# A change to a kernel

A Trainium2 kernel in raw Bass. Each change is traced through the code before it is run; then its result is given, and at the end why.

## The inputs

From the reference program:

~~~python
kernel_name = 'mk_audio_tower_d1_tok_audfeat4096_r4_b67b80'
~~~

The reference program's inputs, by name, type and shape:

~~~text
x: float32 [32, 256, 256]
L0_tok_W_proj: float32 [1024, 1024]
L0_tok_b_proj: float32 [1024]
L0_tok_ln_g: float32 [1024]
L0_tok_ln_b: float32 [1024]
L0_tok_W_wgen: float32 [1024, 40]
L0_tok_b_wgen: float32 [40]
L0_tok_W_ff: float32 [1024, 1024]
L0_tok_b_ff: float32 [1024]
L0_attn_w_qkv: float32 [1536, 1024]
L0_attn_b_qkv: float32 [1536]
L0_attn_w_o: float32 [1024, 512]
L0_attn_b_o: float32 [1024]
L0_ffn_up: float32 [16, 64, 256]
L0_ffn_down: float32 [16, 256, 64]
L0_ffn_perm: int32 [1024]
~~~

## The kernel

This version passes the check below. Parts that the changes do not touch are left out, as marked.

~~~python
import concourse.bass as bass
from concourse import mybir
from contextlib import ExitStack
BATCH, FRAMES, CHANNELS, STRIDE = 32, 256, 256, 4
SEQ = FRAMES // STRIDE
D = CHANNELS * STRIDE
TOKENS = BATCH * SEQ
P = 128
KB = D // P
N = 512
CH = TOKENS // N
TILES = N // P
TAPS, CONV_HEADS = 5, 8
LOGITS = TAPS * CONV_HEADS
# ... lines 15 to 17 left out
FF_HEADS, FF_IN, FF_MID = 16, 64, 256
FFB = 2 * FF_MID // P
# ... lines 20 to 25 left out
UNITS = TILES * CONV_HEADS
def audio_tower(nc, x_t, w_proj, w_ff, w_gen, w_qkv_t, w_o_t, up, down, vecs, perm, *outs):
# ... lines 28 to 33 left out
    stat_s = nc.dram_tensor("stat_s", [2 * CH, 2, N], F32, kind="Internal").ap()
    band_s = nc.dram_tensor("band_s", [UNITS * BAND], F32, kind="Internal").ap()
    ctx = ExitStack()
    with ctx:
        base = (nc.sbuf_base + 63) // 64 * 64
        def place(name, shape, dt, at):
            return nc.alloc_sbuf_tensor_at(name, shape, dt, offset=base + at)
        def sem(name):
            return ctx.enter_context(nc.semaphore(name))
        KIB = 1024
        R1, R2, CONST = 0, 64 * KIB, 128 * KIB
        STAGE = CONST + 7 * KIB
        LNT = STAGE + 8 * KIB
        E = LNT + 10 * KIB
# ... lines 48 to 65 left out
        stage = place("stage", [P, 4, N], F32, STAGE)
# ... lines 67 to 110 left out
        xc_l = place("xc_l", [P, KB, N], F32R, E + 16 * KIB)
        qk = place("qk", [P, 2, N], F32, E + 32 * KIB)
        pr = place("pr", [P, 2, N], F32, E + 40 * KIB)
        pt = place("pt", [P, 2, N], F32, E + 44 * KIB)
        vo = place("vo", [P, N], F32, E + 52 * KIB)
        wo_h = place("wo_h", [P, PAIRS, D], F32R, R2)
        wo_l = place("wo_l", [P, PAIRS, D], F32R, R2 + 16 * KIB)
        vs_h = place("vs_h", [P, PAIRS, N], F32R, R1)
        vs_l = place("vs_l", [P, PAIRS, N], F32R, R1 + 8 * KIB)
        vs = place("vs", [P, PAIRS, N], F32, E + 16 * KIB)
        vs0 = place("vs0", [P, PAIRS, N], F32, LNT)
# ... lines 122 to 129 stand in the diff
        hg = place("hg", [P, 2 * KB, N], F32, R2 + 16 * KIB)
# ... lines 131 to 138 stand in the diff
        masks_ok = sem("masks_ok")
        stage_ld = [sem(f"stage_ld{i}") for i in range(4)]
        w_hi = sem("w_hi")
        w_lo_v = sem("w_lo_v")
        w_lo_g = sem("w_lo_g")
        wg_ok = sem("wg_ok")
        zero_ok, band_zeroed = sem("zero_ok"), sem("band_zeroed")
        a_ld = [sem(f"a_ld{k}") for k in range(KB)]
        a_hi, a_lo, a_used, a_mm, a_ev = (sem(s) for s in ("a_hi", "a_lo", "a_used", "a_mm", "a_ev"))
        a_st = [sem(f"a_st{g}") for g in range(2)]
        ln_pool, ln_mean, ln_d, ln_sq, ln_var, ln_std, ln_rstd = (
            sem(s) for s in ("ln_pool", "ln_mean", "ln_d", "ln_sq", "ln_var", "ln_std", "ln_rstd"))
        st_copied, mean_st, rstd_st = sem("st_copied"), sem("mean_st"), sem("rstd_st")
        b_ld, y_cent = sem("b_ld"), sem("y_cent")
        y_scaled, y_b, yr_hi, yr_lo, yr_used, lg_ev, lgt_mm = (
            sem(s) for s in ("y_scaled", "y_b", "yr_hi", "yr_lo", "yr_used", "lg_ev", "lgt_mm"))
        sm5, exp5, skewed = (sem(s) for s in ("sm5", "exp5", "skewed"))
        band_ld = [sem(f"band_ld{i}") for i in range(2)]
        yt_mm, at_mm, yt_ev, ar_ev = (
            sem(s) for s in ("yt_mm", "at_mm", "yt_ev", "ar_ev"))
        cv_mm, cv_hi, cv_lo, ff_mm, ff_ev, ff_add = (
            sem(s) for s in ("cv_mm", "cv_hi", "cv_lo", "ff_mm", "ff_ev", "ff_add"))
        res_ld = [sem(f"res_ld{i}") for i in range(2)]
        fo_st = [sem(f"fo_st{i}") for i in range(4)]
        c_ld, xc_sc, xc_hi, xc_lo, xc_used = (sem(s) for s in ("c_ld", "xc_sc", "xc_hi", "xc_lo", "xc_used"))
        v_mm, v_ev, qk_mm, q_ev, k_ev = (
            sem(s) for s in ("v_mm", "v_ev", "qk_mm", "q_ev", "k_ev"))
        s_mm, s_masked, s_max, s_sub, s_exp, s_sum, s_rec, s_norm = (
            sem(s) for s in ("s_mm", "s_masked", "s_max", "s_sub", "s_exp", "s_sum", "s_rec", "s_norm"))
        pt_mm, pt0_ev, pt1_ev, pv_mm, vo_ev, vo_st = (
            sem(s) for s in ("pt_mm", "pt0_ev", "pt1_ev", "pv_mm", "vo_ev", "vo_st"))
        vs_ld, vs_hi, vs_lo, vs_used, o_mm, o_ev = (
# ... lines 171 to 180 stand in the diff
                    e.wait_ge(s, c * per + k)
            else:
                e.wait_ge(s, c * per + k)
        def chunks(e, first, last, body):
            body(first)
            if last - first > 1:
                with e.Fori(first + 1, last) as c:
                    body(c)
# ... lines 189 to 193 left out
        def weight_units():
            units = []
# ... lines 196 to 199 left out
            for half in range(2):
                for k in range(KB):
                    cols = slice(half * N, half * N + N)
                    units.append((w_ff[k * P:(k + 1) * P, cols], wf_h[:, k, cols], wf_l[:, k, cols], "g"))
            for k in range(KB):
                units.append((w_qkv_t[k * P:(k + 1) * P, 2 * PART:3 * PART], wv_h[:, k, :], wv_l[:, k, :], "v"))
            for k in range(KB):
                for col, h, l, who in ((0, wq_h, wq_l, "g" if k < 4 else "v"), (1, wk_h, wk_l, "v")):
                    units.append((w_qkv_t[k * P:(k + 1) * P, col * PART:(col + 1) * PART],
                                  h[:, k, :], l[:, k, :], who))
            for half in range(2):
                for k in range(PAIRS):
                    cols = slice(half * N, half * N + N)
# ... lines 213 to 220 stand in the diff
            return units
        units = weight_units()
        U_PROJ, U_FF, U_V, U_QK, U_O, U_DN, U_UP, U_END = 0, 16, 32, 40, 56, 64, 68, 72
        lo_before = [[sum(1 for u in units[:n] if u[3] == who) for n in range(len(units) + 1)] for who in "vg"]
# ... lines 225 to 229 left out
        def unit_load(e, u):
# ... lines 231 to 233 left out
            src = units[u][0]
            if U_DN <= u < U_UP:
                for i in range(4):
                    e.dma_start(stage[:, u % 4, i * P:(i + 1) * P].rearrange("p (b d) -> p b d", b=2),
                                src[:, i]).then_inc(stage_ld[u % 4], 16)
            else:
                dst = stage[:, u % 4, :]
                if u >= U_UP:
                    for i in range(2):
                        for s in range(2):
                            e.dma_start(stage[64 * s:64 * s + 64, u % 4, i * FF_MID:(i + 1) * FF_MID],
                                        up[4 * (u - U_UP) + 2 * i + s]).then_inc(stage_ld[u % 4], 16)
                else:
                    e.dma_start(dst, src).then_inc(stage_ld[u % 4], 16)
        def slot_count(u):
            return sum(16 * (4 if v >= U_DN else 1) for v in range(u % 4, u + 1, 4))
        def unit_views(u):
            st = stage[:, u % 4, :]
            if u < U_DN:
# ... lines 253 to 276 stand in the diff
            pe.matmul(o, wh, xh, start=start, stop=False)
            pe.matmul(o, wh, xl, start=False, stop=False)
            return pe.matmul(o, wl, xh, start=False, stop=stop)
        def ln_sum_pool(g, L, blk):
            g.tensor_tensor(acc[:, :], blk(0), blk(1), ALU.add).then_inc(ln_pool, 1)
            for k in range(2, KB):
                since(g, ln_pool, L, 14, k - 1)
                g.tensor_tensor(acc[:, :], acc[:, :], blk(k), ALU.add).then_inc(ln_pool, 1)
# ... lines 285 to 288 left out
        def ln_center_dve(v, L, k, src, dst):
            if k == 0:
                since(v, ln_mean, L, 1, 1)
            v.tensor_tensor(dst, src, bank[LN_BANK][:, :], ALU.subtract).then_inc(ln_d, 1)
# ... lines 293 to 299 left out
        def ln_var_add(g, L, k):
            since(g, ln_sq, L, 8, k + 1)
            if k > 1:
                since(g, ln_pool, L, 14, 7 + k - 1)
            t = squares(L)
            g.tensor_tensor(vacc[:, :], t[:, 0, :] if k == 1 else vacc[:, :], t[:, k % 2, :],
                            ALU.add).then_inc(ln_pool, 1)
# ... lines 307 to 325 left out
        def stat_copy_act(act, L, S):
            since(act, mean_st, S - 1, 16, 16)
            since(act, ln_d, L - 1, 8, 8)
            since(act, ln_mean, L, 1, 1)
            act.activation(mean_t[:, :], bank[LN_BANK][:, :], ACT.Copy).then_inc(st_copied, 1)
# ... lines 331 to 336 left out
        def stat_square_act(act, L, k):
            since(act, ln_d, L, 8, k + 1)
            act.activation(sq[:, k % 2, :], sq[:, k % 2, :], ACT.Square).then_inc(ln_sq, 1)
        def stat_mean_pe(pe, L):
            since(pe, ln_pool, L, 14, 7)
            pe.matmul(bank[LN_BANK][:, :], mean_w[:, :], acc[:, :], start=True, stop=True).then_inc(ln_mean, 1)
        def stat_var_pe(pe, L, S, b=LN_BANK):
            since(pe, ln_pool, L, 14, 14)
            since(pe, st_copied, S, 1, 1)
            for t in range(TILES):
                tokens = vacc[:, :].rearrange("q (p t) -> q t p", t=TILES)[:, t, :]
                mm = pe.matmul(bank[b][:, t:t + 1], tokens, mean_w[:, 0:1],
                               start=True, stop=True)
            mm.then_inc(ln_var, 1)
        def stat_std_act(act, L, b=LN_BANK):
            since(act, ln_var, L, 1, 1)
            S = L - CH if isinstance(L, int) and L >= 2 * CH else L
            since(act, rstd_st, S - 1, 16, 16)
            act.activation(rstd4[:, :], bank[b][:, 0:TILES], ACT.Sqrt, bias=eps[:, 0:1]).then_inc(ln_std, 1)
        def stat_recip_dve(v, L):
            since(v, ln_std, L, 1, 1)
            v.reciprocal(rstd4[:, :], rstd4[:, :]).then_inc(ln_rstd, 1)
        block = ctx.enter_context(nc.Block())
        @block.sync
        def _(sp):
# ... lines 362 to 388 left out
            def b_load(n):
# ... lines 390 to 399 left out
                dst = db0 if n == 0 else db
# ... lines 401 to 403 left out
            def band_skew(n):
# ... lines 405 to 409 left out
                dst = band_s.rearrange("(u n) -> u n", u=UNITS)[:, 0:P * (P + 1)]
                dst = dst.rearrange("u (t n) -> t u n", t=P)[:, :, 0:TAPS]
                sp.dma_start(dst, wk5[:, :, :]).then_inc(skewed, 16)
            def band_load(n):
# ... lines 414 to 418 left out
                src = band_s.rearrange("(u n) -> u n", u=UNITS)[:, TAPS - 1:TAPS - 1 + P * P]
                src = src.rearrange("u (p n) -> p u n", p=P)
                dst = band0 if n == 0 else band
                for i in range(2):
                    part = slice(i * UNITS // 2, (i + 1) * UNITS // 2)
# ... lines 424 to 506 left out
            for c in range(CH):
# ... lines 508 to 511 left out
                for m in range(PAIRS):
# ... lines 513 to 515 left out
                    if c + 1 == CH and m == 0:
                        for u in range(U_O + 4, U_DN):
                            unit_load(sp, u)
                    if c + 1 == CH and m == 1:
                            h2_load(0)
                            for u in range(U_DN, U_UP):
                                unit_load(sp, u)
            vs_load(1)
            h2_load(1)
            for u in range(U_UP, U_END):
                unit_load(sp, u)
# ... lines 527 to 536 stand in the diff
                if c > 0:
                    stat_store(CH + c - 1, 0)
                for g in range(2):
                    sp.wait_ge(o_ev, 8 * c + 4 * g + 4)
                    sp.dma_start(h2_s[c][g * 4 * P:(g + 1) * 4 * P, :].rearrange("(k p) n -> p k n", p=P),
                                 h2[c % 2][:, 4 * g:4 * g + 4, :]).then_inc(o_st[c % 2][g], 16)
                if c > 0 and c + 1 < CH:
                    h2_load(c + 1)
                if c > 0:
                    stat_store(CH + c - 1, 1)
# ... lines 547 to 557 stand in the diff
                g.memset(t[:, :], value).then_inc(masks_ok, 1)
            g.wait_ge(masks_ok, 7)
            g.affine_select(out=ident[:, :], in_=ident[:, :], compare_op=ALU.not_equal, fill=1.0, base=0,
                            pattern=[[-1, P]], channel_multiplier=1).then_inc(masks_ok, 1)
            for s in range(P // SEQ):
                part = slice(s * SEQ, (s + 1) * SEQ)
                g.wait_ge(masks_ok, 8 + 3 * s)
                g.affine_select(out=valid[part, :], in_=valid[part, :], compare_op=ALU.is_ge, fill=0.0,
                                base=1 - TAPS, pattern=[[1, TAPS]], channel_multiplier=1).then_inc(masks_ok, 1)
                g.wait_ge(masks_ok, 9 + 3 * s)
                g.affine_select(out=maskf[part, part], in_=maskf[part, part], compare_op=ALU.is_gt, fill=0.0,
                                base=0, pattern=[[1, SEQ]], channel_multiplier=-1).then_inc(masks_ok, 1)
                g.wait_ge(masks_ok, 10 + 3 * s)
                g.memset(negs[part, part], MASKED).then_inc(masks_ok, 1)
            g.wait_ge(masks_ok, 14)
            g.tensor_copy(masked[:, :], maskf[:, :]).then_inc(masks_ok, 1)
            for part in range(2):
                g.wait_ge(masks_ok, 15 + part)
                g.affine_select(out=fold[:, :], in_=fold[:, :], compare_op=ALU.not_equal, fill=1.0,
                                base=-part * LOGITS, pattern=[[-1, LOGITS]], channel_multiplier=1).then_inc(masks_ok, 1)
# ... lines 578 to 589 left out
            for k in range(1, KB):
                g.wait_ge(ln_sq, 8 * (CH - 1) + k + 1)
                g.wait_ge(ln_pool, 14 * (CH - 1) + 7 + k - 1)
                g.tensor_tensor(vacc[:, :], d3[:, 0, :] if k == 1 else vacc[:, :], d3[:, k, :],
                                ALU.add).then_inc(ln_pool, 1)
# ... lines 595 to 597 left out
            def b_add(c, m):
                since(g, ff_ev, c, 8, m + 1)
                since(g, res_ld[m % 2], c, 64, 16 * (m // 2 + 1))
                g.tensor_tensor(fo[m % 4][:, :], fo[m % 4][:, :], res[:, m % 2, :], ALU.add).then_inc(ff_add, 1)
# ... lines 602 to 615 left out
            for u in range(U_V, U_O):
                if units[u][3] == "g":
                    unit_lo(g, u)
            with g.Fori(1, CH) as n:
                c_sum(n)
                ln_var_pool(g, n + CH)
                since(g, ln_rstd, n + CH, 1, 1)
                for k in range(KB):
                    g.tensor_tensor(dc[:, k, :], dc[:, k, :], rstd[:, :], ALU.mult).then_inc(xc_sc, 1)
            g.wait_ge(v_mm, 4 * CH)
# ... lines 626 to 634 stand in the diff
                for k in range(1, SUM_SPLIT):
                    g.wait_ge(o_ev, 8 * c + k + 1)
                    stat_sum_pool(g, 2 * CH + c, k, lambda i: h2[c % 2][:, i, :])
            def gather(n, ks=range(KB)):
                for half in range(2):
# ... lines 640 to 688 stand in the diff
            def a_high(c, k):
                since(act, a_ld[k], c, 16, 16)
                released(act, c - 1, k, KB, a_used, a_mm)
                act.activation(xa_h[:, k, :], xs[:, k, :], ACT.Copy).then_inc(a_hi, 1)
# ... lines 693 to 698 left out
            act.activation(wg[:, :, 0, :], wg_raw[:, :, :], ACT.Copy).then_inc(wg_ok, 1)
# ... lines 700 to 724 left out
            def y_base(n, k):
# ... lines 726 to 728 left out
                src, dst = (db0, yb0) if isinstance(n, int) and n == 0 else (db, yb)
                act.activation(dst[:, k, :], src[:, k, :], ACT.Identity,
                               bias=vec[:, LN_B + k:LN_B + k + 1]).then_inc(y_b, 1)
            def y_high(n, k):
                since(act, yr_used, n, 8, k - 1)
                src = db0 if isinstance(n, int) and n == 0 else db
# ... lines 735 to 804 left out
            def b_step(c, ahead):
                first = isinstance(c, int) and c == 0
# ... lines 807 to 868 left out
            def vs_high(c, ks):
                for k in ks:
                    since(act, vs_ld, c, 16, 16)
                    released(act, c - 1, k, PAIRS, vs_used, o_mm)
                    src = vs0 if c == 0 else vs
                    act.activation(vs_h[:, k, :], src[:, k, :], ACT.Copy).then_inc(vs_hi, 1)
# ... lines 875 to 878 left out
            def c_step(c, ahead):
# ... lines 880 to 906 left out
                if not ahead:
                    for u in range(U_O + 4, U_DN):
                        unit_hi(act, u)
                c_pt(c, 2, PT_BANK if ahead else PT_LAST[0])
                c_softmax_exp(c, 3)
                if ahead:
# ... lines 913 to 919 stand in the diff
                if not ahead:
                    c_vals(c, 3)
            chunks(act, 0, CH - 1, lambda c: c_step(c, True))
            c_step(CH - 1, False)
            def xd_high(n, k):
                since(act, xd_sc, n, 8, k + 1)
                since(act, up_mm, n - 1, 32, 4 * k + 4)
                act.activation(xd_h[:, k, :], dd[:, k, :], ACT.Copy).then_inc(xd_hi, 1)
            for c in range(CH):
                if c > 0:
                    L = 2 * CH + c - 1
# ... lines 931 to 937 left out
                else:
                    for half in range(2):
                        act.wait_ge(o_st[0][half], 16 * (CH // 2))
                    xd_high(0, 0)
                    xd_high(0, 1)
                if c > 0:
                    stat_std_act(act, L, VAR_BANK)
                if c + 1 < CH:
                    vs_high(c + 1, [PAIRS - 1])
                if c == 1:
                    for u in range(U_UP, U_END):
# ... lines 949 to 977 stand in the diff
                since(v, a_hi, c, 8, k + 1)
                v.tensor_tensor(xa_l[:, k, :], xs[:, k, :], xa_h[:, k, :].bitcast(F32),
                                ALU.subtract).then_inc(a_lo, 1)
            for k in range(KB):
# ... lines 982 to 986 left out
            v.tensor_tensor(wg[:, :, 1, :], wg_raw[:, :, :], wg[:, :, 0, :].bitcast(F32), ALU.subtract).then_inc(wg_ok, 1)
# ... lines 988 to 997 left out
            def y_center(n, k):
# ... lines 999 to 1001 left out
                v.tensor_tensor(t[:, k, :], t[:, k, :], mt[:, :], ALU.subtract).then_inc(y_cent, 1)
            def y_scale(n, k):
                since(v, y_cent, n, 8, k + 1)
                t = db0 if isinstance(n, int) and n == 0 else db
                v.scalar_tensor_tensor(out=t[:, k, :], in0=t[:, k, :], scalar=vec[:, LN_G + k:LN_G + k + 1],
                                       in1=rt[:, :], op0=ALU.mult, op1=ALU.mult).then_inc(y_scaled, 1)
# ... lines 1008 to 1012 left out
            def y_low(n, k):
                since(v, y_b, n, 8, k + 1)
                since(v, yr_hi, n, 8, k + 1)
                src = yb0 if isinstance(n, int) and n == 0 else yb
                v.tensor_tensor(yr_l[:, k % 2, :], src[:, k, :], yr_h[:, k % 2, :].bitcast(F32),
                                ALU.subtract).then_inc(yr_lo, 1)
            def gates(n):
                since(v, lgt_mm, n, 1, 1)
                since(v, skewed, n - 1, 16, 16)
                per = [P, UNITS, TAPS]
# ... lines 1023 to 1106 left out
            def c_softmax_in(c, m):
                for j in range(2):
                    i = 2 * m + j + 1
                    S = bank[4 + j]
# ... lines 1111 to 1148 left out
            def o_low(c, ks):
                for k in ks:
                    since(v, vs_hi, c, 4, k + 1)
                    src = vs0 if c == 0 else vs
# ... lines 1153 to 1185 left out
            def o_evac(c, ms):
                for m in ms:
                    v.wait_ge(o_ld[c % 2][m // 4], 16 * (c // 2 + 1))
                    v.wait_ge(o_mm, 8 * c + m + 1)
                    v.scalar_tensor_tensor(out=h2[c % 2][:, m, :], in0=bank[m][:, :],
                                           scalar=vec[:, B_O + m:B_O + m + 1], in1=h2[c % 2][:, m, :],
                                           op0=ALU.add, op1=ALU.add).then_inc(o_ev, 1)
            def o_sum(c):
                for m in range(SUM_SPLIT, KB):
                    v.wait_ge(o_ev, 8 * c + m + 1)
                    v.wait_ge(ln_pool, 14 * (2 * CH + c) + m - 1)
                    v.tensor_tensor(acc[:, :], acc[:, :], h2[c % 2][:, m, :], ALU.add).then_inc(ln_pool, 1)
            def o_center(c, ks):
                for k in ks:
# ... lines 1200 to 1226 stand in the diff
                if c > 0:
                    o_center(c - 1, range(4))
                o_evac(c, A_GROUPS[0])
                for k in range(4, KB) if c > 0 else ():
                    o_center(c - 1, [k])
                    if c == CH - 1:
                        d_prep(0, [k - 4])
# ... lines 1234 to 1236 left out
                if c == CH - 1:
                    xd_low(0, 0)
                    xd_low(0, 1)
                o_evac(c, A_GROUPS[2])
                if c + 1 < CH:
                    o_low(c + 1, [PAIRS - 1])
                o_sum(c)
# ... lines 1244 to 1284 stand in the diff
            def a_group(c, g, k):
                ms = A_GROUPS[g]
                if k == 0:
                    since(pe, a_ev, c - 1, 8, ms[-1] + 1)
                    if g == 2 and isinstance(c, int) and c == CH - 1:
                        pe.wait_ge(st_copied, c)
                    elif g == 2:
# ... lines 1292 to 1296 left out
                for m in ms:
                    cols = slice(m * P, (m + 1) * P)
                    mm = split3(pe, bank[m][:, :], (wp_h[:, k, cols], wp_l[:, k, cols]),
                                (xa_h[:, k, :], xa_l[:, k, :]), k == 0, k == KB - 1)
                    if k == KB - 1:
                        mm.then_inc(a_mm, 1)
                if g == 2 and k < KB - 1:
                    mm.then_inc(a_used, 1)
# ... lines 1305 to 1320 left out
            def gate_block(n, k):
# ... lines 1322 to 1327 left out
                for whole in (True, False) if k == 0 else (False, True):
                    if whole:
                        mm = pe.matmul(bank[7][0:2 * LOGITS, :], wg[:, k, :, :], yr_h[:, k % 2, :],
                                       start=k == 0, stop=k == KB - 1)
                    else:
                        mm = pe.matmul(bank[7][0:LOGITS, :], wg[:, k, 0, :], yr_l[:, k % 2, :],
                                       start=False, stop=False)
                mm.then_inc(yr_used, 1)
            def gate_turn(n):
                for t in range(TILES):
                    mm = pe.matmul(bank[gate_turn_bank(n)][:, t * LOGITS:(t + 1) * LOGITS],
                                   lg[:, t * P:(t + 1) * P], fold[0:2 * LOGITS, :], start=True, stop=True)
                mm.then_inc(lgt_mm, 1)
            def turn(n, h):
                first = isinstance(n, int) and n == 0
# ... lines 1343 to 1353 left out
                for t in range(TILES):
                    mm = pe.transpose(bank[YT_BANK + h % 2][:, t * P:(t + 1) * P], y[:, h, t * P:(t + 1) * P],
# ... lines 1356 to 1361 left out
                for t in range(TILES):
                    mm = pe.transpose(bank[AT_BANK + h % 2][:, t * P:(t + 1) * P], b[:, h * TILES + t, :],
                                      ident[:, :])
                mm.then_inc(at_mm, 1)
            def conv(n, h):
# ... lines 1367 to 1372 left out
                for t in range(TILES):
                    cols = slice(t * P, (t + 1) * P)
                    mm = pe.matmul(bank[CV_BANK + h % 2][:, cols], yt[:, h % 2, cols], ar[:, h % 2, cols],
                                   start=True, stop=True)
                mm.then_inc(cv_mm, 1)
            def ff_group(c, g, k):
# ... lines 1379 to 1383 left out
                for m in ms:
                    cols = slice(m * P, (m + 1) * P)
                    mm = split3(pe, bank[m][:, :], (wf_h[:, k, cols], wf_l[:, k, cols]),
# ... lines 1387 to 1389 left out
            def b_step(c, ahead):
                first = isinstance(c, int) and c == 0
# ... lines 1392 to 1450 left out
            def c_values(c, ts, beside=None):
# ... lines 1452 to 1459 left out
                for k in range(KB):
# ... lines 1461 to 1465 left out
                    for t in ts:
                        cols = slice(t * P, (t + 1) * P)
                        mm = split3(pe, bank[t][:, :], (xc_h[:, k, cols], xc_l[:, k, cols]),
# ... lines 1469 to 1471 left out
            def c_qk(c, m, beside=None):
                first = isinstance(c, int) and c == 0
# ... lines 1474 to 1479 left out
                for k in range(KB):
# ... lines 1481 to 1484 left out
                    for i, (wh, wl) in enumerate(((wq_h, wq_l), (wk_h, wk_l))):
                        mm = split3(pe, bank[i][:, :], (wh[:, k, cols], wl[:, k, cols]),
# ... lines 1487 to 1493 left out
            def c_scores(c, m):
# ... lines 1495 to 1498 left out
                for t in range(TILES):
                    cols = slice(t * P, (t + 1) * P)
                    for j, r in enumerate(heads):
                        mm = pe.matmul(bank[4 + j][:, cols], qk[r, 0, cols], qk[r, 1, cols], start=True, stop=True)
                        if t == TILES - 1:
                            mm.then_inc(s_mm, 1)
            def c_turn(c, m, banks=PT_BANK):
                for j in range(2):
# ... lines 1507 to 1510 left out
                    for t in range(TILES):
                        cols = slice(t * P, (t + 1) * P)
                        mm = pe.transpose(bank[banks[j]][:, cols], pr[:, j, cols], ident[:, :])
                    mm.then_inc(pt_mm, 1)
            def c_mix(c, m, js=(0, 1)):
                for j in js:
# ... lines 1517 to 1519 left out
                    for t in range(TILES):
                        cols = slice(t * P, (t + 1) * P)
                        mm = pe.matmul(bank[7][:, cols], vv[:, t, m * P:(m + 1) * P], pt[:, j, cols],
# ... lines 1523 to 1555 left out
            def o_group(c, g, k):
# ... lines 1557 to 1567 left out
                for m in ms:
                    cols = slice(m * P, (m + 1) * P)
                    mm = split3(pe, bank[m][:, :], (wo_h[:, k, cols], wo_l[:, k, cols]),
# ... lines 1571 to 1573 left out
                if g == 2 and k < PAIRS - 1:
                    mm.then_inc(vs_used, 1)
# ... lines 1576 to 1602 left out
            def ff_up(c, a, blk):
                if blk == 0:
                    since(pe, xd_lo, c, 8, a + 1)
                since(pe, gelu_ok, c, 32, 4 * a + 2 * blk - 2)
                cols = slice(blk * P, (blk + 1) * P)
                halves = [slice(FF_IN * j, FF_IN * (j + 1)) for j in range(2)]
                passes = ((up_h, xd_h), (up_h, xd_l), (up_l, xd_h))
                for n, (w, x) in enumerate(passes):
                    for j, r in enumerate(halves):
                        mm = pe.matmul(bank[2 * blk + j][:, :], w[r, a, cols], x[r, a, :],
# ... lines 1613 to 1638 stand in the diff
                if blk == VAR_BANK // 2:
# ... lines 1640 to 1647 stand in the diff
TURN_AFTER = [6, 8]
# ... lines 1649 to 1658 stand in the diff
    return 0 if isinstance(n, int) and n == 0 else 7
def kernel(**inputs):
    import numpy as np
    import concourse.bacc as bacc
# ... lines 1663 to 1682 left out
    for name, v in arrays.items():
        v = np.ascontiguousarray(v)
        given[name] = v
        args.append(nc.dram_tensor(name, v.shape, mybir.dt.from_np(v.dtype), kind="ExternalInput").ap())
    for c in range(CH):
        args.append(nc.dram_tensor(f"out_{c}", (D, N), mybir.dt.float32, kind="ExternalOutput").ap())
# ... lines 1689 to 1692 left out
~~~

## The check

Each version is built for the chip and then run in the instruction-level simulator with its race detector on. The run must end, and the outputs must be finite and agree with the reference within bounds. A version can fail by a data race, a semaphore race, a deadlock, NaN or inf, wrong values, a read of memory that it has not written, or a refusal by the build. The simulator fills memory that was never written with NaN and refuses most reads of bytes that still belong to an earlier tile.

## Change 1, to the kernel above

~~~diff
--- before.py
+++ after.py
@@ -122,8 +122,10 @@
         h2 = [place(f"h2_{i}", [P, KB, N], F32, E + 32 * i * KIB) for i in range(2)]
         up_h = place("up_h", [P, KB, FF_MID], F32R, R1 + 16 * KIB)
         up_l = place("up_l", [P, KB, FF_MID], F32R, R1 + 24 * KIB)
-        dn_h = place("dn_h", [P, KB * FFB, P], F32R, R1 + 32 * KIB)
-        dn_l = place("dn_l", [P, KB * FFB, P], F32R, R1 + 48 * KIB)
+        at = R1 + 32 * KIB
+        dn_h = place("dn_h", [P, KB * 2 * len(SPLIT), P], F32R, at) if SPLIT else None
+        dn_l = place("dn_l", [P, KB * 2 * len(SPLIT), P], F32R, at + 8 * KIB * len(SPLIT)) if SPLIT else None
+        dn_f = place("dn_f", [P, KB * 2 * len(PLAIN), P], F32, at + 16 * KIB * len(SPLIT)) if PLAIN else None
         gt = place("gt", [P, FFB, N], F32, R2)
         g_h = place("g_h", [P, FFB, N], F32R, R2 + 8 * KIB)
         g_l = place("g_l", [P, FFB, N], F32R, R1)
@@ -131,8 +133,8 @@
         dd = place("dd", [P, KB, N], F32, R2 + 48 * KIB)
         xd_h = place("xd_h", [P, KB, N], F32R, E)
         xd_l = place("xd_l", [P, KB, N], F32R, E + 16 * KIB)
-        mtd = place("mtd", [P, N], F32, E + 48 * KIB)
-        rtd = place("rtd", [P, N], F32, E + 50 * KIB)
+        mtd = [place(f"mtd{i}", [P, N], F32, at) for i, at in enumerate((E + 48 * KIB, R1 + 8 * KIB))]
+        rtd = [place(f"rtd{i}", [P, N], F32, at) for i, at in enumerate((E + 50 * KIB, R1 + 10 * KIB))]
         bank = [ctx.enter_context(nc.psum_tensor(f"bank{i}", [P, N], F32)) for i in range(8)]
         LN_BANK = 6
         const_ld = sem("const_ld")
@@ -171,10 +173,11 @@
             sem(s) for s in ("vs_ld", "vs_hi", "vs_lo", "vs_used", "o_mm", "o_ev"))
         o_ld = [[sem(f"o_ld{i}{g}") for g in range(2)] for i in range(2)]
         o_st = [[sem(f"o_st{i}{g}") for g in range(2)] for i in range(2)]
-        d_ld, d_cent = sem("d_ld"), sem("d_cent")
-        g_ld, xd_sc, xd_hi, xd_lo = (sem(s) for s in ("g_ld", "xd_sc", "xd_hi", "xd_lo"))
-        up_mm, gelu_ok, g_hi, g_lo, g_used, d_ev, d_st, dn_zero = (
-            sem(s) for s in ("up_mm", "gelu_ok", "g_hi", "g_lo", "g_used", "d_ev", "d_st", "dn_zero"))
+        d_ld, d_cent = [sem(f"d_ld{i}") for i in range(2)], sem("d_cent")
+        xd_sc, xd_hi, xd_lo = (sem(s) for s in ("xd_sc", "xd_hi", "xd_lo"))
+        g_ld, d_st = [sem(f"g_ld{k}") for k in range(KB)], [sem(f"d_st{k}") for k in range(KB)]
+        up_mm, gelu_ok, g_hi, g_lo, g_used, d_ev, dn_zero = (
+            sem(s) for s in ("up_mm", "gelu_ok", "g_hi", "g_lo", "g_used", "d_ev", "dn_zero"))
         def since(e, s, c, per, k):
             if isinstance(c, int):
                 if c * per + k > 0:
@@ -213,8 +216,7 @@
                     units.append((w_o_t[k * P:(k + 1) * P, cols], wo_h[:, k, cols], wo_l[:, k, cols], "g"))
             for head in range(0, FF_HEADS, 4):
                 src = down[head:head + 4].rearrange("h (b p) d -> p h b d", p=P)
-                sl = slice(2 * head, 2 * head + 8)
-                units.append((src, dn_h[:, sl, :], dn_l[:, sl, :], "g"))
+                units.append((src, None, None, "g"))
             for k in range(0, KB, 2):
                 src = up[2 * k:2 * k + 4].rearrange("(a s) d m -> (s d) a m", s=2)
                 units.append((src, up_h[:, k:k + 2, :], up_l[:, k:k + 2, :], "g"))
@@ -253,24 +255,28 @@
                 return [(st, units[u][1], units[u][2])]
             if u >= U_UP:
                 return [(st.rearrange("p (a m) -> p a m", a=2), units[u][1], units[u][2])]
-            v4 = st.rearrange("p (a s b d) -> p a s b d", a=2, s=2, b=2)
-            out_views = []
-            for s in range(2):
-                h, l = (t.rearrange("p (a s b) (c d) -> p a s b c d", a=2, s=2, c=2)[:, :, s, :, s, :]
-                        for t in (units[u][1], units[u][2]))
-                out_views.append((v4[:, :, s], h, l))
-            return out_views
+            return [(dn_stage(u, s), dn_part(dn_h, SPLIT, u, s), dn_part(dn_l, SPLIT, u, s)) for s in SPLIT]
+        def dn_stage(u, s):
+            return stage[:, u % 4, :].rearrange("p (a s b d) -> p a s b d", a=2, s=2, b=2)[:, :, s]
+        def dn_part(t, kinds, u, s):
+            per = 4 * len(kinds)
+            part = t[:, per * (u - U_DN):per * (u - U_DN + 1), :]
+            return part.rearrange("p (a s b) (c d) -> p a s b c d", a=2, b=2, c=2)[:, :, kinds.index(s), :, s, :]
         def unit_hi(act, u):
             act.wait_ge(stage_ld[u % 4], slot_count(u))
-            for i, (st, h, _) in enumerate(unit_views(u)):
+            for st, h, _ in unit_views(u):
                 ins = act.activation(h, st, ACT.Copy)
+            if U_DN <= u < U_UP and not SPLIT:
+                ins = act.activation(dn_part(dn_f, PLAIN, u, 0), dn_stage(u, 0), ACT.Copy)
             ins.then_inc(w_hi, 1)
         def unit_lo(e, u):
             e.wait_ge(w_hi, u + 1)
             e.wait_ge(stage_ld[u % 4], slot_count(u))
             s = w_lo_v if units[u][3] == "v" else w_lo_g
-            for i, (st, h, l) in enumerate(unit_views(u)):
+            for st, h, l in unit_views(u):
                 ins = e.tensor_tensor(l, st, h.bitcast(F32), ALU.subtract)
+            if U_DN <= u < U_UP and 1 in PLAIN:
+                ins = e.tensor_copy(dn_part(dn_f, PLAIN, u, 1), dn_stage(u, 1))
             ins.then_inc(s, 1)
         def split3(pe, o, w_hl, x_hl, start, stop):
             (wh, wl), (xh, xl) = w_hl, x_hl
@@ -527,10 +533,12 @@
             def d_stat_load(n):
                 sp.wait_ge(mean_st, 16 * (CH + n + 1))
                 sp.wait_ge(rstd_st, 16 * (CH + n + 1))
-                if n > 0:
-                    sp.wait_ge(xd_sc, 8 * n)
-                sp.dma_start(mtd[:, :], stat_s[CH + n, 0].partition_broadcast(P)).then_inc(d_ld, 16)
-                sp.dma_start(rtd[:, :], stat_s[CH + n, 1].partition_broadcast(P)).then_inc(d_ld, 16)
+                if n == 1:
+                    sp.wait_ge(o_mm, 8 * CH)
+                if n >= 2:
+                    sp.wait_ge(xd_sc, 8 * (n - 1))
+                sp.dma_start(mtd[n % 2][:, :], stat_s[CH + n, 0].partition_broadcast(P)).then_inc(d_ld[n % 2], 16)
+                sp.dma_start(rtd[n % 2][:, :], stat_s[CH + n, 1].partition_broadcast(P)).then_inc(d_ld[n % 2], 16)
             for c in range(CH):
                 if 1 <= c < CH - 1:
                     vs_load(c + 1)
@@ -547,11 +555,12 @@
                 if c == 1:
                     d_stat_load(0)
             d_stat_load(1)
+            d_stat_load(2)
             stat_store(2 * CH - 1, 0)
             stat_store(2 * CH - 1, 1)
-            for n in range(2, CH):
-                d_stat_load(n)
-            sp.wait_ge(d_st, 16 * KB * CH)
+            d_stat_load(3)
+            for k in range(KB):
+                sp.wait_ge(d_st[k], 16 * CH)
         @block.gpsimd
         def _(g):
             for t, value in ((ident, 0.0), (mean_w, 1.0 / D), (eps, EPS), (valid, 1.0), (maskf, 1.0), (negs, OTHER), (fold, 0.0)):
@@ -626,9 +635,9 @@
             for u in range(U_O, U_DN):
                 unit_lo(g, u)
             g.wait_ge(qk_mm, 8 * CH)
-            g.memset(dn_h[:, :, :].bitcast(F32), 0.0).then_inc(dn_zero, 1)
-            g.memset(dn_l[:, :, :].bitcast(F32), 0.0).then_inc(dn_zero, 1)
-            g.wait_ge(dn_zero, 2)
+            for part in [x[:, :, :].bitcast(F32) for x in (dn_h, dn_l) if SPLIT] + [dn_f[:, :, :] for _ in PLAIN[:1]]:
+                g.memset(part, 0.0).then_inc(dn_zero, 1)
+            g.wait_ge(dn_zero, DN_PARTS)
             for u in range(U_DN, U_UP):
                 unit_lo(g, u)
             def o_sum(c):
@@ -640,49 +649,41 @@
                     g.wait_ge(o_st[n % 2][half], 16 * (n // 2 + 1))
                 if n == 1:
                     g.wait_ge(o_mm, 8 * CH)
-                    g.wait_ge(g_ld, 16 * KB)
-                if n >= 2:
-                    g.wait_ge(d_st, 16 * KB * (n - 1))
                 for k in ks:
+                    if n >= 2:
+                        g.wait_ge(d_st[k], 16 * (n - 1))
                     g.indirect_dma_start(out=hg[:, hg_block(n) + k, :], out_offset=None, in_=h2_s[n],
                                          in_offset=bass.IndirectOffsetOnAxis(ap=rows[:, k:k + 1], axis=0))\
-                     .then_inc(g_ld, 16)
+                     .then_inc(g_ld[k], 16)
             def scatter(c, k):
                 g.wait_ge(d_ev, 8 * c + k + 1)
                 g.indirect_dma_start(out=outs[c],
                                      out_offset=bass.IndirectOffsetOnAxis(ap=rows[:, k:k + 1], axis=0),
-                                     in_=hg[:, hg_block(c) + k, :], in_offset=None).then_inc(d_st, 16)
+                                     in_=hg[:, hg_block(c) + k, :], in_offset=None).then_inc(d_st[k], 16)
             g.wait_ge(const_ld, 32)
             o_sum(0)
             for c in range(1, CH):
                 if c == 2:
                     gather(0, range(4))
                 if c == 3:
-                    g.wait_ge(g_ld, 64)
                     gather(0, range(4, KB))
                 ln_var_pool(g, 2 * CH + c - 1)
                 o_sum(c)
                 if c == 1:
                     for u in range(U_UP, U_END):
                         unit_lo(g, u)
-            def d_scale(n, k):
-                g.wait_ge(d_cent, 8 * n + k + 1)
-                g.tensor_tensor(dd[:, k, :], dd[:, k, :], rtd[:, :], ALU.mult).then_inc(xd_sc, 1)
             gather(1)
-            for c in range(CH):
-                if c > 0 and c + 1 < CH:
-                    gather(c + 1)
-                for a in range(KB + 1):
-                    if c == 0:
-                        for k in STAT_AT.get(a, ()):
-                            if k > 0:
-                                ln_var_add(g, 3 * CH - 1, k)
-                    if c + 1 < CH:
-                        for k in XD_PREP.get(a, ()):
-                            d_scale(c + 1, k)
-                    if a > 0:
-                        scatter(c, a - 1)
-            g.wait_ge(d_st, 16 * KB * CH)
+            for s in range(CH * KB + 1):
+                k = s - STAT_FROM
+                if 0 < k < KB:
+                    ln_var_add(g, 3 * CH - 1, k)
+                if s > 0:
+                    scatter((s - 1) // KB, (s - 1) % KB)
+                n, k = divmod(s - GATHER_AFTER, KB)
+                if 0 <= n < CH - 2:
+                    gather(n + 2, [k])
+            for k in range(KB):
+                g.wait_ge(d_st[k], 16 * CH)
         @block.scalar
         def _(act):
             act.dma_start(wg_raw[:, :, :], w_gen.rearrange("(k p) n -> p k n", p=P)).then_inc(wg_ok, 16)
@@ -913,7 +914,7 @@
                     c_qk(c + 1, 0)
                 c_vals(c, 2)
                 if not ahead:
-                    act.wait_ge(dn_zero, 2)
+                    act.wait_ge(dn_zero, DN_PARTS)
                     for u in range(U_DN, U_UP):
                         unit_hi(act, u)
                 c_pt(c, 3, PT_BANK if ahead else PT_LAST[1])
@@ -949,29 +950,32 @@
                         unit_hi(act, u)
             def gelus(c, a):
                 for i in range(FFB):
-                    since(act, up_mm, c, 32, 4 * a + i + 1)
-                    since(act, g_lo, c, 32, 4 * a + i - 3)
+                    act.wait_ge(up_mm, 32 * c + 4 * a + i + 1)
+                    if 4 * (8 * c + a) >= 4:
+                        if i % 2 in SPLIT:
+                            act.wait_ge(g_lo, halves_done(8 * c + a - 1, i))
+                        else:
+                            act.wait_ge(g_used, 4 * (8 * c + a - 1) + i + 1)
                     act.activation(gt[:, i, :], bank[i][:, :], ACT.Gelu).then_inc(gelu_ok, 1)
-                    since(act, gelu_ok, c, 32, 4 * a + i + 1)
-                    since(act, g_used, c, 32, 4 * a + i - 3)
-                    act.activation(g_h[:, i, :], gt[:, i, :], ACT.Copy).then_inc(g_hi, 1)
-            def d_step(c, ahead):
-                first = isinstance(c, int) and c == 0
-                for a in range(KB):
-                    gelus(c, a)
-                    if first:
-                        if a == 2:
-                            stat_copy_act(act, 3 * CH - 1, 2 * CH - 1)
-                        for k in STAT_AT.get(a - 1, ()):
-                            stat_square_act(act, 3 * CH - 1, k)
-                        for k in XD_FIRST.get(a, ()):
-                            xd_high(0, k)
-                if first:
-                    for k in STAT_AT[KB - 1]:
-                        stat_square_act(act, 3 * CH - 1, k)
-                    stat_std_act(act, 3 * CH - 1)
-            chunks(act, 0, CH - 1, lambda c: d_step(c, True))
-            d_step(CH - 1, False)
+                    if i % 2 in SPLIT:
+                        act.wait_ge(gelu_ok, 32 * c + 4 * a + i + 1)
+                        if 8 * c + a > 0:
+                            act.wait_ge(g_used, 4 * (8 * c + a - 1) + i + 1)
+                        act.activation(g_h[:, i, :], gt[:, i, :], ACT.Copy).then_inc(g_hi, 1)
+            L = 3 * CH - 1
+            for s in range(CH * KB):
+                gelus(s // KB, s % KB)
+                for k in XD_FIRST.get(s, ()):
+                    xd_high(0, k)
+                n, k = divmod(s - PREP_AFTER, KB)
+                if 0 <= n < CH - 1:
+                    xd_high(n + 1, k)
+                if s == 2:
+                    stat_copy_act(act, L, 2 * CH - 1)
+                if 0 <= s - STAT_FROM < KB:
+                    stat_square_act(act, L, s - STAT_FROM)
+                if s == STAT_FROM + KB:
+                    stat_std_act(act, L)
         @block.vector
         def _(v):
             def a_low(c, k):
@@ -1200,27 +1204,22 @@
                     stat_center(v, 2 * CH + c, CH + c, k, h2[c % 2][:, k, :])
             def d_prep(n, ks):
                 for k in ks:
-                    if k == 0 and isinstance(n, int) and n == 0:
-                        v.wait_ge(g_ld, 64)
-                        v.wait_ge(d_ld, 32)
-                    elif k == 0:
-                        since(v, g_ld, n, 16 * KB, 16 * KB)
-                        since(v, d_ld, n, 32, 32)
-                    elif k == 4 and isinstance(n, int) and n == 0:
-                        v.wait_ge(g_ld, 128)
-                    since(v, xd_lo, n - 1, 8, k + 1)
-                    since(v, xd_hi, n - 1, 8, k + 1)
-                    if isinstance(n, int):
-                        dst, src, mean = dd[:, k, :], hg[:, hg_block(n) + k, :], mtd[:, :]
-                    else:
-                        dst, src, mean = dd[:, k:k + 1, :], hg[:, bass.ds(hg_block(n) + k, 1), :], mtd[:, :].unsqueeze(1)
-                    v.tensor_tensor(dst, src, mean, ALU.subtract).then_inc(d_cent, 1)
-                for k in ks if isinstance(n, int) and n == 0 else ():
-                    v.wait_ge(d_cent, k + 1)
-                    v.tensor_tensor(dd[:, k, :], dd[:, k, :], rtd[:, :], ALU.mult).then_inc(xd_sc, 1)
+                    v.wait_ge(g_ld[k], 16 * (n + 1))
+                    v.wait_ge(d_ld[n % 2], 32 * (n // 2 + 1))
+                    if n > 0:
+                        v.wait_ge(xd_lo, 8 * (n - 1) + k + 1)
+                        v.wait_ge(xd_hi, 8 * (n - 1) + k + 1)
+                    v.tensor_tensor(dd[:, k, :], hg[:, hg_block(n) + k, :], mtd[n % 2][:, :],
+                                    ALU.subtract).then_inc(d_cent, 1)
+                for k in ks:
+                    d_scale(n, k)
+            def d_scale(n, k):
+                v.wait_ge(d_cent, 8 * n + k + 1)
+                v.tensor_tensor(dd[:, k, :], dd[:, k, :], rtd[n % 2][:, :], ALU.mult).then_inc(xd_sc, 1)
             def xd_low(n, k):
                 since(v, xd_sc, n, 8, k + 1)
                 since(v, xd_hi, n, 8, k + 1)
+                since(v, up_mm, n - 1, 32, 4 * k + 4)
                 v.tensor_tensor(xd_l[:, k, :], dd[:, k, :], xd_h[:, k, :].bitcast(F32),
                                 ALU.subtract).then_inc(xd_lo, 1)
             for c in range(CH):
@@ -1244,41 +1243,38 @@
                 if 0 < c < CH - 1:
                     stat_recip_dve(v, 2 * CH + c - 1)
             def d_add(c, a):
-                since(v, g_used, c, 32, 4 * a + 4)
-                if isinstance(c, int):
-                    dst, src = hg[:, hg_block(c) + a, :], bank[4 + a % 2][:, :]
-                else:
-                    dst, src = hg[:, bass.ds(hg_block(c) + a, 1), :], bank[4 + a % 2][:, :].unsqueeze(1)
-                v.tensor_tensor(dst, src, dst, ALU.add).then_inc(d_ev, 1)
-            def d_step(c, ahead):
-                first = isinstance(c, int) and c == 0
-                for a in range(KB):
-                    for i in range(FFB):
-                        since(v, g_hi, c, 32, 4 * a + i + 1)
-                        v.tensor_tensor(g_l[:, i, :], gt[:, i, :], g_h[:, i, :].bitcast(F32),
-                                        ALU.subtract).then_inc(g_lo, 1)
-                    if a >= 1:
-                        d_add(c, a - 1)
-                    elif not first:
-                        d_add(c - 1, KB - 1)
-                    if first:
-                        o_center(CH - 1, STAT_AT.get(a, ()))
-                        for k in XD_FIRST.get(a, ()):
-                            xd_low(0, k)
-                        d_prep(0, [k + 2 for k in XD_FIRST.get(a, ()) if k + 2 < KB])
-                        if a == 0:
-                            stat_recip_dve(v, 3 * CH - 2)
-                    if ahead:
-                        d_prep(c + 1, XD_PREP.get(a, ()))
-                        for k in XD_SPLIT.get(a, ()):
-                            since(v, xd_sc, c + 1, 8, k + 1)
-                            since(v, up_mm, c, 32, 4 * k + 4)
-                            v.tensor_copy(xd_h[:, k, :], dd[:, k, :]).then_inc(xd_hi, 1)
-                            xd_low(c + 1, k)
-                if first:
+                v.wait_ge(g_used, 32 * c + 4 * a + 4)
+                dst = hg[:, hg_block(c) + a, :]
+                v.tensor_tensor(dst, bank[4 + a % 2][:, :], dst, ALU.add).then_inc(d_ev, 1)
+            def g_low(c, a, i):
+                v.wait_ge(g_hi, halves_done(8 * c + a, i))
+                if 8 * c + a > 0:
+                    v.wait_ge(g_used, 4 * (8 * c + a - 1) + i + 1)
+                v.tensor_tensor(g_l[:, i, :], gt[:, i, :], g_h[:, i, :].bitcast(F32), ALU.subtract).then_inc(g_lo, 1)
+            for s in range(CH * KB):
+                c, a = divmod(s, KB)
+                parts = [i for i in range(FFB) if i % 2 in SPLIT]
+                for i in parts[:len(parts) // 2]:
+                    g_low(c, a, i)
+                if s > 0:
+                    d_add((s - 1) // KB, (s - 1) % KB)
+                n, k = divmod(s - PREP_AFTER, KB)
+                if 0 <= n < CH - 1:
+                    d_prep(n + 1, [k])
+                for i in parts[len(parts) // 2:]:
+                    g_low(c, a, i)
+                n, k = divmod(s - PREP_AFTER - 1, KB)
+                if 0 <= n < CH - 1:
+                    xd_low(n + 1, k)
+                for k in XD_FIRST.get(s, ()):
+                    xd_low(0, k)
+                d_prep(0, [k + 2 for k in XD_FIRST.get(s, ()) if k + 2 < KB])
+                if s == 0:
+                    stat_recip_dve(v, 3 * CH - 2)
+                if 0 <= s - STAT_FROM < KB:
+                    o_center(CH - 1, [s - STAT_FROM])
+                if s == STAT_FROM + KB:
                     stat_recip_dve(v, 3 * CH - 1)
-            chunks(v, 0, CH - 1, lambda c: d_step(c, True))
-            d_step(CH - 1, False)
             d_add(CH - 1, KB - 1)
         @block.tensor
         def _(pe):
@@ -1613,26 +1609,20 @@
                                        start=n == 0, stop=n == len(passes) - 1)
                 mm.then_inc(up_mm, 2)
             def ff_down(c, a, i):
-                since(pe, g_lo, c, 32, 4 * a + i + 1)
-                if i == 0:
-                    since(pe, d_ev, c, 8, a - 1)
-                n = FFB * a + 2 * (i % 2) + i // 2
-                mm = split3(pe, bank[4 + a % 2][:, :], (dn_h[:, n, :], dn_l[:, n, :]),
-                            (g_h[:, i, :], g_l[:, i, :]), i == 0, i == FFB - 1)
+                head, blk = i % 2, i // 2
+                if i == 0 and 8 * c + a > 1:
+                    pe.wait_ge(d_ev, 8 * c + a - 1)
+                o = bank[4 + a % 2][:, :]
+                if head in SPLIT:
+                    pe.wait_ge(g_lo, halves_done(8 * c + a, i))
+                    n = 2 * len(SPLIT) * a + 2 * SPLIT.index(head) + blk
+                    mm = split3(pe, o, (dn_h[:, n, :], dn_l[:, n, :]), (g_h[:, i, :], g_l[:, i, :]),
+                                i == 0, i == FFB - 1)
+                else:
+                    pe.wait_ge(gelu_ok, 32 * c + 4 * a + i + 1)
+                    n = 2 * len(PLAIN) * a + 2 * PLAIN.index(head) + blk
+                    mm = pe.matmul(o, dn_f[:, n, :], gt[:, i, :], start=i == 0, stop=i == FFB - 1)
                 mm.then_inc(g_used, 1)
-            def d_step(c, ahead):
-                for a in range(KB):
-                    for blk in range(2):
-                        if a + 1 < KB:
-                            ff_up(c, a + 1, blk)
-                        elif ahead:
-                            ff_up(c + 1, 0, blk)
-                        ff_down(c, a, 2 * blk)
-                        ff_down(c, a, 2 * blk + 1)
-                    if isinstance(c, int) and c == 0 and a == 1:
-                        stat_mean_pe(pe, 3 * CH - 1)
-                if isinstance(c, int) and c == 0:
-                    stat_var_pe(pe, 3 * CH - 1, 2 * CH - 1)
             pe.wait_ge(o_ev, 8 * (CH - 1) + 4)
             wait_units(pe, U_END)
             for blk in range(2):
@@ -1640,8 +1630,17 @@
                     pe.wait_ge(ln_std, 3 * CH - 1)
                 ff_up(0, 0, blk)
             pe.wait_ge(o_ev, 8 * CH)
-            chunks(pe, 0, CH - 1, lambda c: d_step(c, True))
-            d_step(CH - 1, False)
+            for s in range(CH * KB):
+                c, a = divmod(s, KB)
+                for blk in range(2):
+                    if s + 1 < CH * KB:
+                        ff_up((s + 1) // KB, (s + 1) % KB, blk)
+                    ff_down(c, a, 2 * blk)
+                    ff_down(c, a, 2 * blk + 1)
+                if s == 1:
+                    stat_mean_pe(pe, 3 * CH - 1)
+                if s == STAT_FROM + KB - 1:
+                    stat_var_pe(pe, 3 * CH - 1, 2 * CH - 1)
 A_GROUPS = [(0, 1, 2), (3, 4, 5), (6, 7)]
 YT_BANK, AT_BANK, CV_BANK = 0, 2, 4
 GATES_AT = [{0: (0,), 1: (1, 2), 2: (3, 4), 3: (5, 6), 4: (7,)}, {4: (0, 1), 5: (2, 3), 6: (4, 5), 7: (6, 7)}]
@@ -1649,10 +1648,12 @@
 PT_BANK, PT_LAST = (2, 3), ((6, 3), (6, 7))
 SUM_SPLIT = 5
 VAR_BANK = 3
-XD_PREP = {3: (0, 1), 4: (2, 3), 5: (4, 5), 6: (6, 7)}
 XD_FIRST = {0: (2, 3), 1: (4, 5), 2: (6, 7)}
-STAT_AT = {2: (0, 1), 4: (2, 3), 5: (4,), 6: (5,), 7: (6, 7)}
-XD_SPLIT = {4: (0, 1), 5: (2, 3), 6: (4, 5), 7: (6, 7)}
+SPLIT, PLAIN = (0,), (1,)
+DN_PARTS = 2 * (len(SPLIT) > 0) + (len(PLAIN) > 0)
+PREP_AFTER, STAT_FROM, GATHER_AFTER = 3, 5, 4
+def halves_done(s, i):
+    return 2 * len(SPLIT) * s + len(SPLIT) * (i // 2) + SPLIT.index(i % 2) + 1
 def hg_block(n):
     return (n + 1) % 2 * KB
 def gate_turn_bank(n):
~~~

### Trace

1. The diff, hunk by hunk.
 - Placement: `dn_h`, `dn_l` shrink to 16 blocks each, and `dn_f` (F32) is new.
 - `mtd`/`rtd` become pairs, the second at `R1 + 8 KiB` and `R1 + 10 KiB`.
 - Semaphores: `d_ld` becomes two; `g_ld` and `d_st` become one per `k`.
 - Weight units: down units carry no views; `dn_stage`, `dn_part` are new; `unit_hi`/`unit_lo` change.
 - SP: `d_stat_load` uses pairs and new waits, and the load order changes.
 - Pool: the memsets become three; `gather` and `scatter` use per-`k` semaphores; two `g_ld` waits go; the last phase becomes one flat loop; `d_scale` leaves Pool.
 - ACT, DVE, PE: the last phase becomes a flat loop over `s = 0..31`; odd heads use a single F32 matmul from `gt`.
 - Constants: `SPLIT=(0,)`, `PLAIN=(1,)`, `DN_PARTS`, `PREP_AFTER=3`, `STAT_FROM=5`, `GATHER_AFTER=4`, `halves_done`.

2. Space of the down weights. A block is 128 × 4 = 512 bytes and 16 blocks are 8 KiB. `dn_h` is at R1+32, `dn_l` at R1+40, `dn_f` at R1+48, ending at R1+56 KiB. The old pair filled R1+32 to R1+64, so the new ones lie inside bytes already released by `g.wait_ge(qk_mm, 8 * CH)`.

3. Are the down blocks indexed alike on both sides? `dn_part` has `per = 4`; unit 64+q writes blocks 4q..4q+3, pair a' and half b at 4q+2a'+b. With a = 2q+a', that is 2a+b. `ff_down` reads `2 * 1 * a + 0 + blk`. The columns are half `s`: 0..63 for head 0 in `dn_h`/`dn_l`, 64..127 for head 1 in `dn_f`. The other halves come from the memsets. `DN_PARTS = 3` matches three increments. This closes.

4. Who writes `dn_f`? Pool, in `unit_lo`: `e.tensor_copy(dn_part(dn_f, PLAIN, u, 1), dn_stage(u, 1))`, which carries the unit's `w_lo_g` increment. The subtraction before it has none, but each Q7 core runs its share in order and the increment needs all cores, so both are done. PE stands behind `wait_units(pe, U_END)`, whose body is left out.

5. Is the mixed accumulation group legal? Order i = 0..3: i=0 is split with `start=True`, i=1 plain, i=2 split, i=3 plain with `stop=True`. Only the first matmul in bank `4 + a % 2` has the clearing flag, as the PSUM page of the Trainium skill asks. F32 operands are used the same way by the scores matmul on `qk`. The bank is released by `d_ev >= s - 1`.

6. Counts for `g_hi`, `g_lo`. Two per step: `halves_done(s,0) = 2s+1`, `halves_done(s,2) = 2s+2`, in the order they are issued. `gt[1]` and `gt[3]` are overwritten only after `g_used >= 4(s-1)+i+1`, the plain matmul that reads them; `gt[0]`, `gt[2]` after `g_lo` of the previous step, which itself follows `g_hi`. `g_h` and `g_l` both wait for `g_used` of the previous step. `ff_up` at step 6, blk 0, waits `gelu_ok >= 22`, which is gelus 0 and 1 of step 5. All close.

7. `mtd[1]` at R1+8 KiB overlaps `vs_l`. The load for n=1 waits `o_mm >= 32`, the end of all output matmuls. `g_l` ends at R1+8 KiB and `up_h` begins at R1+16. The n=2 load waits `xd_sc >= 8`, n=3 waits 16; these follow the last reads of the pair. DVE waits `d_ld[n % 2] >= 32 * (n // 2 + 1)`: 32, 32, 64, 64. The n=2 load follows the DVE use that waited for 32, so no increment of it can meet that wait.

8. Deadlock at a middle step, s=6. DVE: `g_low(6,0)` needs PE's `ff_up(6,0)` (PE step 5) and `g_used` 21. `d_add` of step 5 needs `g_used` 24. `d_prep(1,[3])` needs `gather(1)`. `xd_low(1,2)` needs ACT's step 5. `o_center` 1 feeds ACT's square 1, then Pool's `ln_var_add` 1 at its step 6. Pool reaches that step after `scatter` 4, which needs DVE step 5. No cycle. At s=12 PE's `stat_var_pe` needs Pool's add 7, which needs DVE and ACT step 12 and only matmuls issued before it. No cycle there either.

9. The per-`k` gather semaphore. Increments on `g_ld[k]` come from gathers 0, 1, 2, 3; the DVE wait is `v.wait_ge(g_ld[k], 16 * (n + 1))`. Can gather n+1 be in flight while the wait for gather n is pending?
 - n+1 = 2: `gather(2,[k])` is issued at Pool step 4+k, after `scatter` of step 3+k, which waits `d_ev >= 4+k`. That `d_add` is at DVE step 4+k, after `d_prep(1,[k])` at DVE step 3+k. Closed.
 - n+1 = 3: Pool step 12+k, after DVE step 12+k's `d_add`; `d_prep(2,[k])` is at 11+k. Closed.
 - n+1 = 1, k=0..3: Pool's `o_sum(3)` waits up to `o_ev >= 29`, that is m=4 of chunk 3. DVE evacuates m=0..2, then runs `d_prep(0,[k - 4])` for 0..3, and evacuates the later group after that, so the waits on `g_ld[0..3]` came first. Closed, given that group 1 is evacuated in lines 1234 to 1236.
 - n+1 = 1, k=4..7: step 10.

10. `gather(0, range(4, KB))` is issued at Pool's c=3, and `gather(1)` soon after the c loop. The diff removes `g.wait_ge(g_ld, 16 * KB)` under `if n == 1`. What remains there is `o_st[1] >= 16` and `o_mm >= 32`; between the gathers stand `ln_var_pool` and `o_sum(3)`. None depends on gather 0's rows 4..7. DVE waits for those only at s=0 (k=4,5) and s=1 (k=6,7), through `d_prep(0, [k + 2 ...])`, and Pool has no wait on these before `gather(1)`. PE's `o_mm` does not require them.

11. Values for `g_ld[4]`: gather(0,4) adds 16 and gather(1,4) adds 16, both possibly in flight, while DVE waits for 16 to read block 1. The DMA page of the Trainium skill says that two in-flight DMAs sharing a semaphore can let such a wait pass before the earlier one has landed, and that the same queue does not order completion. So 16 may be made up from both. Other block, same semaphore: a wait that different increments can meet.

12. `d_st[k]`: gather(2,k) waits 16 before `scatter(1,k)` is issued (step 9+k against 4+k); gather(3,k) waits 32 before `scatter(2,k)`. The last two scatters are covered by the full total 64. Closed.

13. Weighing: layout, counts, accumulation and the flat schedule close. The open place is `g_ld[4..7]`, where the removed wait was the only thing that kept gather 1 behind gather 0. It is a matter of missing order, so it does not need an unlucky schedule to be reported. DVE's reading of `hg` early would be its consequence. The forecast is a semaphore race.

Verdict before the run: it fails with a semaphore race (chance of passing: 22 in 100).

### Result

The version failed with a semaphore race.

~~~text
SemaphoreRace: DVE (I-5291) waits for semaphore $215 g_ld4 >= 16, which can be met by Pool (I-1418) (incremented it to 16) and also by Pool (I-1476) (incremented it to 32): on hardware the wait may pass after either.
~~~

## Trying a fix

Steps 10 and 11 found this fault. DVE's I-5291 waits for `g_ld4` >= 16; Pool's I-1418 is gather 0 and I-1476 gather 1. The repair must order `gather(1)` after gather 0's increment, per `k`, which also spares `k` = 0..3 from relying on left-out lines.

~~~diff
--- before.py
+++ after.py
@@ -651,4 +651,6 @@
                     g.wait_ge(o_mm, 8 * CH)
                 for k in ks:
+                    if n == 1:
+                        g.wait_ge(g_ld[k], 16)
                     if n >= 2:
                         g.wait_ge(d_st[k], 16 * (n - 1))
~~~

Gather 1's increment of each `g_ld[k]` now comes after all 16 of gather 0, so it is ordered after the increments that DVE's wait counted. At Pool's wait only gather 0 has touched the semaphore, and that transfer depends on nothing later, so no cycle arises. Gathers 2 and 3 are ordered through `d_ev`. The remaining risk is a second fault in the new flat schedule that the first one hid. Chance of passing: 85 in 100.

The patched version passed the check.

The patched version passed, so the added order ends the reported race; it was not run on a chip. It cures the fault: each row's gather 1 now follows gather 0's full count. It gives up the overlap of the two gathers of one row. For rows 0 to 3 the wait adds order that step 9 had already found, on a left-out line. Waiting for rows 4 to 7 before the loop would also serve, but would hold row 0 back. The "must" before the patch is too strict: an order of each row's gather 1 after DVE's wait for gather 0 would satisfy the same rule.

## Why change 1 failed

The rule that decides: where two DMAs increment one semaphore, an increment that a wait did not count is safe only when it is ordered after the wait, or after the increments that the wait counted. The DMA page of the Trainium skill gives the ground for it: with two DMAs in flight on one semaphore, 16 may be a mixture of both. A chip could therefore subtract the mean from rows that have not landed. In the passing kernel the removed wait, 128 on one shared semaphore, finished gather 0 before gather 1 was issued.

The trace in hindsight. The forecast was right. Steps 10 and 11 decided it, and they hold. Step 9 for rows 0 to 3 rests on the left-out DVE lines in the last chunk, as it says; step 10 takes `ln_var_pool` as harmless although its body is left out; step 4 leaves the body of `wait_units` unseen. The patched version changes only the waits in `gather` and passes, so the simulator found no fault in the layout, flat loops, `d_ld` pair and `d_st` counts closed in steps 2 to 8 and 12.

To carry over. When a wait between two DMAs that increment one semaphore is removed, check that the consumer's wait for the first DMA is passed, or the first DMA's full count has arrived, before the second DMA can be issued. Where the semaphore is one per row, check each row by itself.
